# Transformer layer: cross-attention, relative-position self-attention and ternary-weight feed-forward

A Trainium2 kernel in raw Bass, and a series of changes to it. Each change is traced through the code, then its result is given.

The kernel first runs cross-attention over a long context, two batches at a time. It then runs a dense phase over tiles of 128 rows, in which `dense(t, c1, c2, c3)` overlaps three stages of neighbouring tiles: projections and relative scores of tile `t`, attention of tile `t - 1`, feed-forward of tile `t - 2`. The tensor engine writes PSUM banks such as `ws`, `wr`, `ww`, `u_ps` and the halves of `scores_ps`, and the scalar and vector engines copy results out. GpSimd computes powers, low parts and bias sums, and the sync queue issues DMAs, among them a store and reload through `skew` that shifts the relative scores. Counting semaphores order the engines: a signalling instruction adds one and a DMA sixteen, and in the dense phase most consumers wait for a count that grows with the tile number.

## The inputs

The reference program's inputs, by name, type and shape:

~~~text
x: float32 [16, 64, 512]
ctx_768: float32 [16, 1601, 384]
L0_xattn_ln1_g: float32 [512]
L0_xattn_ln1_b: float32 [512]
L0_xattn_ln2_g: float32 [384]
L0_xattn_ln2_b: float32 [384]
L0_xattn_Wq: float32 [512, 512]
L0_xattn_bq: float32 [512]
L0_xattn_Wk: float32 [384, 512]
L0_xattn_bk: float32 [512]
L0_xattn_Wv: float32 [384, 512]
L0_xattn_bv: float32 [512]
L0_xattn_Wo: float32 [512, 512]
L0_xattn_bo: float32 [512]
L0_attn_Wq: float32 [512, 512]
L0_attn_bq: float32 [512]
L0_attn_Wk: float32 [512, 512]
L0_attn_bk: float32 [512]
L0_attn_Wv: float32 [512, 512]
L0_attn_bv: float32 [512]
L0_attn_Wo: float32 [512, 512]
L0_attn_bo: float32 [512]
L0_attn_rel_emb: float32 [1023, 32]
L0_ffn_W1: float32 [2048, 512]
L0_ffn_b1: float32 [2048]
L0_ffn_W2: float32 [512, 2048]
L0_ffn_b2: float32 [512]
~~~

## The kernel

This version passes the check below. Parts that the changes do not touch are left out, as marked.

~~~python
from contextlib import ExitStack
import concourse.bass as bass
from concourse import mybir
F32 = mybir.dt.float32
F16 = mybir.dt.float16
BF16 = mybir.dt.bfloat16
ALU = mybir.AluOpType
ACT = mybir.ActivationFunctionType
AX = mybir.AxisListType
P = 128
def build_program(nc, A, out, dump=None):
    B, L, D = A["x"].shape
    _, S, DC = A["ctx_768"].shape
    E = A["L0_xattn_Wq"].shape[1]
    ROWS = B * L
    NT = ROWS // P
    KD, KC, KE = D // P, DC // P, E // P
    FT = S // P
    TAIL = S - FT * P
    NJ = FT + 1
    GROUPS = [range(0, 4), range(4, 9), range(9, NJ)]
    NG = len(GROUPS)
    GROUP_OF = {j: g for g, js in enumerate(GROUPS) for j in js}
    BANKT = 512 // L
    SCALE = float(E) ** -0.5
    EPS = 1e-5
    ctx = ExitStack()
    with ctx:
        def sb(name, shape, dt=F32, stack=ctx):
            return stack.enter_context(nc.sbuf_tensor(name, shape, dt))
        def sem(name):
            return ctx.enter_context(nc.semaphore(name))
        bank = [ctx.enter_context(nc.psum_tensor(f"bank{i}", [P, 512], F32)) for i in range(2)]
        scores_ps = [ctx.enter_context(nc.psum_tensor(f"scores_ps{i}", [P, 1024], F32)) for i in range(2)]
        u_ps = ctx.enter_context(nc.psum_tensor("u_ps", [P, 512], F32))
        max_ps = ctx.enter_context(nc.psum_tensor("max_ps", [P, 512], F32))
        ones_f = sb("ones_f", [P, P])
        ident_f = sb("ident_f", [P, P])
        ident_h = sb("ident_h", [P, P], F16)
        ones_h = sb("ones_h", [P, P], F16)
        minus_half = sb("minus_half", [P, 16])
        x_sb = sb("x_sb", [P, NT, D])
        VEC = {}
        rows = 0
        for key, n in (("xattn_ln1_g", KD), ("xattn_ln1_b", KD), ("xattn_bq", KE), ("xattn_bk", KE),
                       ("xattn_ln2_g", KC), ("xattn_ln2_b", KC), ("xattn_bv", KE), ("attn_bq", KD),
# ... lines 47 to 49 left out
        NVEC = rows
        vec = sb("vec", [P, NVEC])
        vec_s = sb("vec_s", [P, NVEC])
        def cols(key, c):
            return vec_s[:, VEC[key][0] + c:VEC[key][0] + c + 1]
        def col(key, c):
            return vec[:, VEC[key][0] + c:VEC[key][0] + c + 1]
# ... lines 57 to 63 left out
        AREA = 173 * 1024 + 288
# ... lines 65 to 86 left out
        DENSE_KEPT = at
# ... lines 88 to 96 left out
        F = A["L0_ffn_b1"].shape[0]
        KF = F // P
        H = D // A["L0_attn_rel_emb"].shape[1]
        DH = D // H
        HC = P // DH
        HP = H // 2
        REL = 2 * L
        MAXP = (A["L0_attn_rel_emb"].shape[0] + 1) // 2
# ... lines 105 to 111 left out
        DENSE_BIG = at
        WPIECE = 4 * F // 4
        wsum_raw, _ = carve(0, [P, 4, WPIECE])
        def pair(shape, dt=F32):
            nonlocal at
            v0, at = carve(at, shape, dt)
            v1, at = carve(at, shape, dt)
            return [v0, v1]
        NPART = 3
# ... lines 121 to 180 left out
            wraw[i], at = carve(at, [P, WPIECE])
        wraw += early_wraw
        def sm(a, n=1):
            return small[:, a:a + n]
        STAT1, MV1, VE1, RS1, STAT2, MV2, VE2, RS2 = 0, 6, 8, 9, 10, 16, 18, 19
        WSUM, WSCALE, WTHR, WNTHR, BMAX, FS, FINV, BEXP = 20, 28, 30, 32, 39, 40, 41, 42
        ksc = sm(48, KD)
        skew = nc.dram_tensor("skew", (P, H * REL), F32, kind="Internal").ap()
        ws, wr, ww = bank[0], bank[1], max_ps
        gbank = [scores_ps[1][:, 0:512], scores_ps[1][:, 512:1024]]
        names = """consts_ready ident_ready vec_loaded vec_T vec_ready wq_loaded wk_loaded
            ln_stat ln_aggr ln_var ln_rstd ln_done xT_ready yT_out prep_ps prep_out uc_ready a_fp32 a_part
            xvo_loaded wo_ps wo_out sel_ready raw_tail_zero bn_done aggr_done var_ready negmu_ready rstd_ready nb_ready xn_done hi_ready lo_ready
            tp_ready evac_done score_done max_a max_b max_tail max_all maxT_ready maxq_ready maxbc_ready maxbc_copied
            sub_done exp_done ph_ready pl_ready pv_done rz_ready c_ready out_stored
            dense_loaded rows_loaded abv_loaded zeros_done rel_ps rel_step ab_step wsum_done wthr_ready neg_done ter_done turned_w_ps turned_w
            small_done
            c2_ready o_ps o_taken yT_ps yT_taken q2_ps q2_taken k2_ps k2_taken v2_ps v2_taken
            g_ps g_taken g_stored r_loaded s_ps s_step clip_done radd_done rowmax_done rowsub_done rowexp_done rowsum_done
            inv_step pn_done pt_ps pt_taken ctx_ps ctx_taken ao_ps ao_taken zT_ps zh_taken zT_taken f_ps gelu_done
            gh_ready gl_ready0 gl_ready1 out_ps out_ready x1_step st1 ag1 va1 rs1 y_ready st2 ag2 va2 rs2 z_ready xb_ready
            xb2_ready stored ab2_step""".split()
        s = {n: sem(n) for n in names}
        raw_loaded = [[sem(f"raw_loaded{u}{g}") for g in range(NG)] for u in range(2)]
        x_loaded = [sem(f"x_loaded{h}") for h in range(2)]
        wsum_loaded = [sem(f"wsum_loaded{i}") for i in range(4)]
        wraw_loaded = [sem(f"wraw_loaded{i}") for i in range(4)]
        acur_loaded = [sem(f"acur_loaded{u}") for u in range(2)]
        ctx_in = A["ctx_768"]
        NAF = NPART * (KC + 1)
        tb = [scores_ps[0][:, 0:512], scores_ps[0][:, 512:1024], scores_ps[1][:, 0:512], scores_ps[1][:, 512:1024]]
        xb3 = [bank[0], bank[1], max_ps]
        OUT_WKT = KE
        OUT_WQT = OUT_WKT + KE
        OUT_S = OUT_WQT + KE
        OUT_T = OUT_S + KE
        OUT_QK = OUT_T + KD
        OUT_UC = OUT_QK + 1
        OUT_C = OUT_UC + 1
        XVO_TURNED, XVO_ROW = KE, KE + KC + 1
        WO_OUT = KE
        XVO_EARLY = KE + 2
        EXTRA = {0: ("fold", 0, tb[2], ("a_fp32", KC + 1)),
                 2: ("fold", 1, tb[3], ("a_fp32", KC + 1)),
                 4: ("xvo", XVO_EARLY, u_ps, ("wo_out", WO_OUT + XVO_EARLY - 2)),
                 6: ("fold", 2, tb[2], ("a_fp32", NAF + 1)),
                 8: ("xvo", XVO_EARLY + 1, tb[3], ("a_fp32", NAF + 2)),
                 10: ("fold", 3, u_ps, ("wo_out", WO_OUT + XVO_EARLY)),
                 12: ("xvo", XVO_EARLY + 2, tb[2], ("a_fp32", NAF + 3))}
        FBANK = [wr, ww, wr, ww]
        TURN_AT = [{"k": [0], "relative": [1, 2], "values": [3]},
                   {"scores": [4], "xattn_o": [5], "y_turn": [6], "q": [7], "k": [8], "relative": [9], "att_turn": [10, 11],
                    "values": [12], "att_values": [13], "att_o": [14, 15]}]
        W_BUF = [0, 1, 2, 3, 0, 1, 0, 1]
        W_BEFORE = {4: 0, 5: 1, 6: 4, 7: 5}
        NW = 8
        def w_piece(i):
            if i < NW // 2:
                return A["L0_ffn_W1"].rearrange("(c p) e -> p c e", p=P)[:, 4 * i:4 * i + 4, :]
            return A["L0_ffn_W2"].rearrange("(c p) e -> p c e", p=P)[:, i - 4:i - 3, :]
        def before(k, u):
            return (k, 0) if u == 1 else (k - 1, 1)
        def after(k, u):
            return (k, 1) if u == 0 else (k + 1, 0)
        def turned(u, j):
            return bank[(u + j) % 2][:, 0:KC * P].bitcast(F16).rearrange("p (h c k) -> p h c k", h=2, c=KC)
        PV_AT = {j: (2, [j + 5]) for j in range(8)}
        PV_AT |= {9: (1, [0, 1]), 10: (1, [2]), 11: (1, [3]), 12: (1, [4])}
        def back(k, u, d):
            return (k, u) if d == 0 else back(*before(k, u), d - 1)
        def at_least(eng, semaphore, value):
            if not (isinstance(value, int) and value <= 0):
                eng.wait_ge(semaphore, value)
        def wait_alone(eng, semaphore, value):
            eng.wait_ge(s["ident_ready"], 1)
            eng.wait_ge(semaphore, value)
        out_rows = out.rearrange("b l d -> (b l) d")
        def rows(t):
            return slice(t * P, (t + 1) * P) if isinstance(t, int) else bass.ds(t * P, P)
        def tile(t):
            return x_sb[:, t, :] if isinstance(t, int) else x_sb[:, bass.ds(t, 1), :].squeeze(1)
# ... lines 262 to 272 left out
        def _(sp):
# ... lines 274 to 295 left out
            def load_a(n, u):
                sp.dma_start(acur[u][:, :, :], a_all[:, n, :, :] if isinstance(n, int) else
                             a_all[:, bass.ds(n, 1), :, :].squeeze(1)).then_inc(acur_loaded[u], 16)
            sp.wait_ge(s["a_part"], NAF)
            load_a(0, 0)
            load_a(1, 1)
            def load_next(k, u, between=None):
                for g in range(NG):
                    wait_alone(sp, s["lo_ready"], NJ * 2 * k + NJ * u + GROUPS[g][-1] + 1)
# ... lines 305 to 309 left out
            def load_for_sum(i):
                if i >= 4:
                    sp.wait_ge(s["wsum_done"], i - 3)
                src = w_piece(i)
                sp.dma_start(wsum_raw[:, i % 4, :].rearrange("p (c e) -> p c e", c=src.shape[1]), src).then_inc(wsum_loaded[i % 4], 16)
# ... lines 315 to 321 left out
            for h in range(HC):
                sp.dma_start(rel_rows[:, h, :], A["L0_attn_rel_emb"][first_rel:first_rel + REL, :]).then_inc(s["rows_loaded"], 16)
            for dst, key in ((xbo, "xattn_bo"), (abo, "attn_bo"), (fb2, "ffn_b2")):
                sp.dma_start(dst, A["L0_" + key].partition_broadcast(P)).then_inc(s["rows_loaded"], 16)
            def more_for_sum(g):
                load_for_sum(4 + g)
                if g == NG - 1:
                    load_for_sum(NW - 1)
# ... lines 330 to 338 left out
            def load_w(i):
                if i in W_BEFORE:
                    sp.wait_ge(s["ter_done"], W_BEFORE[i] + 1)
                src = w_piece(i)
                sp.dma_start(wraw[W_BUF[i]].rearrange("p (c e) -> p c e", c=src.shape[1]), src).then_inc(wraw_loaded[W_BUF[i]], 16)
            for i in range(4):
                load_w(i)
            sp.wait_ge(s["xb_ready"], 1)
            sp.dma_start(abv, A["L0_attn_bv"].partition_broadcast(P)).then_inc(s["abv_loaded"], 16)
            for i in range(4, 6):
                load_w(i)
            def skew_store(t):
                at_least(sp, s["radd_done"], t)
                sp.wait_ge(s["g_taken"], KD * (t + 1))
                sp.dma_start(skew, gs.rearrange("p h r -> p (h r)")).then_inc(s["g_stored"], 16)
            def skew_load(t):
                sp.wait_ge(s["g_stored"], 16 * (t + 1))
                for v in range(2):
                    src = bass.AP(tensor=skew.tensor, offset=v * L * H * REL + L - 1, ap=[[H * REL - 1, L], [REL, H], [1, L]])
                    sp.dma_start(rsk[v * L:(v + 1) * L, :, :], src).then_inc(s["r_loaded"], 16)
            def store(t):
                wait_alone(sp, s["out_ready"], t + 1)
                sp.dma_start(out_rows[rows(t), :], ot).then_inc(s["stored"], 16)
            def dense(t, c1, c2, c3):
                if c1:
                    skew_store(t)
# ... lines 365 to 373 left out
        def _(pool):
# ... lines 375 to 396 left out
            def low_part(k, u, j):
                n = 2 * k + u
                m = P if j < FT else TAIL
                pool.wait_ge(s["hi_ready"], NJ * n + j + 1)
                pool.tensor_tensor(xl[u][0:m, j, :], raw[u][0:m, j, :], xh[u][0:m, j, :], ALU.subtract).then_inc(s["lo_ready"], 1)
            def p_low(k, u):
                n = 2 * k + u
                pool.wait_ge(s["ph_ready"], n + 1)
                pool.tensor_tensor(pl[u][:, :, :], pf[u][:, :, :], ph[u][:, :, :], ALU.subtract).then_inc(s["pl_ready"], 1)
# ... lines 406 to 425 left out
            def pw(a, b, t, var, done):
                pool.wait_ge(s[var], t + 1)
                pool.tensor_tensor(sm(b), sm(a), minus_half[:, 0:1], ALU.pow).then_inc(s[done], 1)
            pool.wait_ge(s["c_ready"], B)
            pool.affine_select(out=anti_f[:, :], in_=ones_f[:, :], compare_op=ALU.is_equal, fill=0.0, base=-(P - 1),
                               pattern=[[1, P]], channel_multiplier=1).then_inc(s["rel_step"], 1)
            pool.wait_ge(s["rel_step"], 1)
            pool.wait_ge(s["rows_loaded"], 16 * (HC + 3))
            pool.tensor_tensor(xbo, xbo, xvo_bias, ALU.add).then_inc(s["xb_ready"], 1)
            pool.wait_ge(s["xb_ready"], 1)
            def with_bias(ts):
                for t in ts:
                    pool.tensor_tensor(x_sb[:, t, :], x_sb[:, t, :], xbo, ALU.add).then_inc(s["xb_ready"], 1)
            with_bias([0])
            pool.memset(kbd, 0.0).then_inc(s["zeros_done"], 1)
            pool.memset(vbd, 0.0).then_inc(s["zeros_done"], 1)
            def dense(t, c1, c2, c3):
                if c1:
                    pw(VE1, RS1, t, "va1", "rs1")
                if isinstance(t, int) and t == 0:
                    with_bias(range(1, NT))
                if c2:
                    pw(VE2, RS2, t - 1, "va2", "rs2")
# ... lines 449 to 453 left out
        def _(act):
            act.wait_ge(s["ident_ready"], 1)
            act.copy(ident_h[:, :], ident_f[:, :]).then_inc(s["ident_ready"], 1)
            act.copy(ones_h[:, :], ones_f[:, :]).then_inc(s["ident_ready"], 1)
            act.wait_ge(s["vec_ready"], 2)
            for e in range(KE):
                act.wait_ge(s["prep_ps"], e + 1)
                act.copy(wkT[:, e, 0:DC], tb[e][:, 0:DC]).then_inc(s["prep_out"], 1)
            for e in range(KE):
                act.wait_ge(s["prep_ps"], KE + e + 1)
                act.copy(wqT[:, e, :], tb[e]).then_inc(s["prep_out"], 1)
            act.wait_ge(s["prep_ps"], 2 * KE + 2)
            for e in range(KE):
# ... lines 467 to 470 left out
            for c in range(KD):
                act.wait_ge(s["prep_ps"], 2 * KE + 3 + c)
                act.activation(wqk[:, c, :], tb[c][:, 0:DC + 1], ACT.Identity, bias=0.0, scale=col("xattn_ln1_g", c)).then_inc(s["prep_out"], 1)
            act.wait_ge(s["prep_ps"], 2 * KE + KD + 4)
            act.copy(u_const[:, :], u_ps[:, 8:8 + KC]).then_inc(s["prep_out"], 1)
            act.copy(c_const[:, :], u_ps[:, 16:17]).then_inc(s["prep_out"], 1)
            def rows_out(h):
                for t in range(NT // 2 * h, NT // 2 * (h + 1)):
                    act.wait_ge(s["xT_ready"], t + 1)
                    act.copy(yT_all[:, :, t * P:(t + 1) * P], xb3[t % 3][:, :].rearrange("p (c r) -> p c r", c=KD)).then_inc(s["yT_out"], 1)
            def parts_out(h, part, cs=range(KC + 1)):
                HB = 512 // L
                for c in cs:
                    act.wait_ge(s["a_fp32"], NAF * h + (KC + 1) * part + c + 1)
                    if c < KC:
                        dst = a_all[:, h * HB:(h + 1) * HB, KC * part + c, :]
                        act.copy(dst, a_f[:, c, :].rearrange("p (b l) -> p b l", l=L)).then_inc(s["a_part"], 1)
                    else:
                        r = slice((0, 64, 96)[part], P)
                        act.copy(a_all[r, h * HB:(h + 1) * HB, NPART * KC, :],
                                 a_f[r, c, :].rearrange("p (b l) -> p b l", l=L)).then_inc(s["a_part"], 1)
            def xvo_out(i, src):
# ... lines 493 to 496 left out
                elif i <= XVO_TURNED:
                    act.copy(wvT[:, i - 1, :], src[:, 0:DC]).then_inc(s["wo_out"], 1)
                elif i < XVO_ROW:
                    m = i - XVO_TURNED - 1
                    act.activation(xwvo[:, m, :], src[:, :], ACT.Identity, bias=0.0, scale=col("xattn_ln2_g", m)).then_inc(s["wo_out"], 1)
                else:
                    act.copy(xvo_bias, src[:, :]).then_inc(s["wo_out"], 1)
            rows_out(0)
            rows_out(1)
# ... lines 506 to 511 left out
            def norm(k, u, j):
                n = 2 * k + u
                m = P if j < FT else TAIL
                act.wait_ge(s["nb_ready"], NG * n + GROUP_OF[j] + 1)
                act.activation(raw[u][0:m, j, :], raw[u][0:m, j, :], ACT.Identity, bias=nb[u][0:m, j:j + 1],
                               scale=rs[u][0:m, j:j + 1]).then_inc(s["xn_done"], 1)
            def high_part(k, u, j):
                n = 2 * k + u
                m = P if j < FT else TAIL
                act.wait_ge(s["xn_done"], NJ * n + j + 1)
                at_least(act, s["pv_done"], NJ * (n - 2) + j + 1 if not isinstance(n, int) or n >= 2 else 0)
                act.copy(xh[u][0:m, j, :], raw[u][0:m, j, :]).then_inc(s["hi_ready"], 1)
            def exps(k, u):
                n = 2 * k + u
                act.wait_ge(s["sub_done"], n + 1)
                act.activation(pf[u][:, :, :], pf[u][:, :, :], ACT.Exp, bias=0.0, scale=1.0).then_inc(s["exp_done"], 1)
            def p_high(k, u):
                n = 2 * k + u
                act.wait_ge(s["exp_done"], n + 1)
                act.copy(ph[u][:, :, :], pf[u][:, :, :]).then_inc(s["ph_ready"], 1)
            def magnitudes(i):
                act.wait_ge(wsum_loaded[i % 4], 16 * (i // 4 + 1))
                act.activation(wsum_raw[:, i % 4, :], wsum_raw[:, i % 4, :], ACT.Abs, bias=0.0, scale=1.0,
                               accum_out=sm(WSUM + i)).then_inc(s["wsum_done"], 1)
            def step(k, u, first=False, extra=None):
                for j in range(NJ):
                    norm(k, u, j)
# ... lines 539 to 576 left out
            def row_exp(t):
                act.wait_ge(s["rowsub_done"], t + 1)
                act.activation(psb, ssb, ACT.Exp, bias=0.0, scale=1.0).then_inc(s["rowexp_done"], 1)
            def pt_out(t):
                for i in range(2):
                    act.wait_ge(s["pt_ps"], 2 * t + i + 1)
                    at_least(act, s["ctx_ps"], 2 * t)
                    act.copy(ptT[:, 4 * i:4 * i + 4, :].rearrange("p a b -> p (a b)"), gbank[i]).then_inc(s["pt_taken"], 1)
            def yT_out(t):
                act.wait_ge(s["yT_ps"], t + 1)
                at_least(act, s["v2_ps"], t)
                act.copy(yT.rearrange("p a b -> p (a b)"), ws[:, :]).then_inc(s["yT_taken"], 1)
            def q_out(t):
                act.wait_ge(s["q2_ps"], t + 1)
                for m in range(KD):
                    act.activation(q2T[:, m, :], wr[:, m * P:(m + 1) * P], ACT.Identity, bias=col("attn_bq", m), scale=1.0).then_inc(s["q2_taken"], 1)
            def k_out(t):
                if isinstance(t, int) and t == 0:
                    act.wait_ge(s["zeros_done"], 2)
                    act.wait_ge(s["small_done"], 1)
                act.wait_ge(s["k2_ps"], t + 1)
                for m in range(KD):
                    for h in range(HC):
                        act.activation(kbd[h * DH:(h + 1) * DH, m, :, h, :],
                                       ww[h * DH:(h + 1) * DH, m * P:(m + 1) * P].rearrange("p (b j) -> p b j", b=2), ACT.Identity,
                                       bias=ksc[h * DH:(h + 1) * DH, m:m + 1], scale=DH ** -0.5).then_inc(s["k2_taken"], 1)
            def g_out(t, cs):
                for c in cs:
                    act.wait_ge(s["g_ps"], KD * t + c + 1)
                    if c == cs[0]:
                        at_least(act, s["g_stored"], 16 * t)
                    act.copy(gs[:, HC * c:HC * (c + 1), :].rearrange("p a b -> p (a b)"), gbank[c % 2]).then_inc(s["g_taken"], 1)
            def z_out(t):
                act.wait_ge(s["zT_ps"], t + 1)
                at_least(act, s["f_ps"], 4 * t)
                act.copy(zh.rearrange("p a b -> p (a b)"), ww[:, :]).then_inc(s["zh_taken"], 1)
            def turned_out(t, place):
                if not isinstance(t, int) or t > 1:
                    return
                for g in TURN_AT[t].get(place, []):
                    act.wait_ge(s["turned_w_ps"], g + 1)
                    i, half = g // 2, g % 2
                    src = u_ps[:, :].bitcast(F16)
                    if i < NW // 2:
                        act.copy(w1T[:, 2 * half:2 * half + 2, 4 * i * P:4 * (i + 1) * P], src.rearrange("p (o f) -> p o f", o=2)).then_inc(s["turned_w"], 1)
                    else:
                        act.copy(w2T[:, 8 * half:8 * half + 8, (i - 4) * P:(i - 3) * P], src.rearrange("p (f o) -> p f o", f=8)).then_inc(s["turned_w"], 1)
            def dense(t, c1, c2, c3):
                turned_out(t, "scores")
# ... lines 626 to 632 left out
                if c3:
                    gelus(t - 2, [3])
                if c2:
                    row_exp(t - 1)
                if c1:
                    q_out(t)
                    turned_out(t, "q")
                    k_out(t)
                    turned_out(t, "k")
                    g_out(t, range(KD))
                turned_out(t, "relative")
                if c2:
                    pt_out(t - 1)
                for place in ("att_turn", "values", "att_values", "att_o"):
                    turned_out(t, place)
            run_dense(act, dense)
        @block.tensor
        def _(pe):
            pe.wait_ge(s["ident_ready"], 3)
# ... lines 652 to 717 left out
            def extra(j):
                kind, i, dst, (readers, count) = EXTRA[j]
                pe.wait_ge(s[readers], count)
                if kind == "fold":
                    fold(1, i, dst)
# ... lines 723 to 765 left out
            def turn_max(k, u):
                pe.wait_ge(s["max_all"], 2 * k + u + 1)
                pe.transpose(max_ps[:, 0:P], mx[:, :], ident_f[:, :]).then_inc(s["maxT_ready"], 1)
            def spread_max(k, u):
                pe.wait_ge(s["maxq_ready"], 2 * k + u + 1)
                pe.matmul(max_ps[:, P:P + L], mq[:, 0:1].to_broadcast([L, P]), ident_f[0:L, 0:L], start=True,
                          stop=True).then_inc(s["maxbc_ready"], 1)
# ... lines 773 to 818 left out
            def small_sums():
                pe.wait_ge(s["rel_step"], 1)
                pe.wait_ge(s["rows_loaded"], 16 * (HC + 3))
                pe.matmul(wr[:, 0:REL], rel_rows.rearrange("r h d -> r (h d)"), anti_f[:, :], start=True, stop=True).then_inc(s["rel_ps"], 1)
                pe.wait_ge(s["wsum_done"], NW)
                pe.matmul(ww[:, 0:NW], ones_f[:, :], sm(WSUM, NW), start=True, stop=True).then_inc(s["rel_ps"], 1)
                pe.wait_ge(s["ab_step"], 1)
                pe.transpose(gbank[0][0:1, 0:P], sm(BMAX), ident_f[:, :]).then_inc(s["rel_ps"], 1)
                pe.wait_ge(s["ab_step"], 2)
                pe.matmul(gbank[1][:, 0:2], ones_f[0:1, :], small[0:1, 44:46], start=True, stop=True).then_inc(s["rel_ps"], 1)
            def turn_w(t, place):
                if not isinstance(t, int) or t > 1:
                    return
                for g in TURN_AT[t].get(place, []):
                    i, half = g // 2, g % 2
                    pe.wait_ge(s["ter_done"], i + 1)
                    at_least(pe, s["turned_w"], g)
                    for b in range(8):
                        at = (b % 4) * D + (2 * half + b // 4) * P if i < NW // 2 else (8 * half + b) * P
                        ins = pe.transpose(u_ps[:, b * P // 2:(b + 1) * P // 2].bitcast(F16), wter[i % 3][:, at:at + P], ident_h[:, :])
                    ins.then_inc(s["turned_w_ps"], 1)
            def xattn_o(t):
                pe.wait_ge(s["c2_ready"], t + 1)
                at_least(pe, s["ao_taken"], t - 1)
                for c in range(KC):
                    ins = pe.matmul(ws[:, :], c2T[:, c, :], xwvo[:, c, :], start=(c == 0), stop=(c == KC - 1))
                ins.then_inc(s["o_ps"], 1)
            def att_scores(t):
                pe.wait_ge(s["k2_taken"], KD * HC * (t + 1))
                pe.wait_ge(s["q2_taken"], KD * (t + 1))
                at_least(pe, s["ctx_taken"], 4 * t)
                for c in range(KD):
                    for v in range(2):
                        ins = pe.matmul(scores_ps[0][v * L:(v + 1) * L, c * HC * L:(c + 1) * HC * L], q2T[:, c, v * L:(v + 1) * L],
                                        kbd[:, c, v, :, :].rearrange("p h j -> p (h j)"), start=True, stop=True)
                ins.then_inc(s["s_ps"], 1)
            def ffn_in(t, f4s):
                for f4 in f4s:
                    if f4 == 0:
                        pe.wait_ge(s["zT_taken"], t + 1)
                    if f4 >= 2:
                        pe.wait_ge(s["gelu_done"], KF * t + 4 * (f4 - 1))
                    for f in range(4):
                        for c in range(KD):
                            for z in (zh, zl):
                                ins = pe.matmul(FBANK[f4][:, f * P:(f + 1) * P], w1T[:, c, (4 * f4 + f) * P:(4 * f4 + f + 1) * P], z[:, c, :],
                                                start=(c == 0 and z is zh), stop=(c == KD - 1 and z is zl))
                    ins.then_inc(s["f_ps"], 1)
            def att_turn(t):
                pe.wait_ge(s["pn_done"], t + 1)
                for i in range(2):
                    for q in range(4):
                        hp = 4 * i + q
                        ins = pe.transpose(gbank[i][:, q * P:(q + 1) * P], psb[:, 2 * hp:2 * hp + 2, :].rearrange("p a b -> p (a b)"), ident_f[:, :])
                    ins.then_inc(s["pt_ps"], 1)
            def y_turn(t):
                pe.wait_ge(s["y_ready"], t + 1)
                for c in range(KD):
                    ins = pe.transpose(ws[:, c * P:(c + 1) * P], yn[:, c * P:(c + 1) * P], ident_f[:, :])
                ins.then_inc(s["yT_ps"], 1)
            def ffn_out(t, half):
                pe.wait_ge(s["gl_ready%d" % half], t + 1)
                if half == 0:
                    at_least(pe, s["out_ready"], t)
                for f in range(KF // 2 * half, KF // 2 * (half + 1)):
                    for g in (gh, gl):
                        ins = pe.matmul(u_ps[:, :], g[:, f, :], w2T[:, f, :], start=(f == 0 and g is gh), stop=(f == KF - 1 and g is gl))
                if half == 1:
                    ins.then_inc(s["out_ps"], 1)
            def att_values(t):
                pe.wait_ge(s["pt_taken"], 2 * (t + 1))
                pe.wait_ge(s["v2_taken"], 4 * (t + 1))
                for i in range(2):
# ... lines 892 to 895 left out
                    ins.then_inc(s["ctx_ps"], 1)
            def q_or_k(t, dst, w, done, c3):
                pe.wait_ge(s["yT_taken"], t + 1)
                if c3:
# ... lines 900 to 903 left out
                ins.then_inc(s[done], 1)
            def att_o(t):
                pe.wait_ge(s["ctx_taken"], 4 * (t + 1))
                for c in range(KD):
                    ins = pe.matmul(ws[:, :], ctxT[:, c, :], awo[:, c, :], start=(c == 0), stop=(c == KD - 1))
                ins.then_inc(s["ao_ps"], 1)
            def relative(t):
                pe.wait_ge(s["q2_taken"], KD * (t + 1))
                at_least(pe, s["pt_taken"], 2 * (t - 1))
                for c in range(KD):
                    if c >= 2:
                        pe.wait_ge(s["g_taken"], KD * t + c - 1)
                    pe.matmul(gbank[c % 2], q2T[:, c, :], relbd.rearrange("p h r -> p (h r)"), start=True, stop=True).then_inc(s["g_ps"], 1)
            def values(t):
                pe.wait_ge(s["q2_taken"], KD * (t + 1))
                for c in range(KD):
                    ins = pe.matmul(wr[:, :], yT[:, c, :], awv[:, c, :], start=(c == 0), stop=(c == KD - 1))
                ins.then_inc(s["v2_ps"], 1)
            def z_turn(t):
                pe.wait_ge(s["z_ready"], t + 1)
                for c in range(KD):
                    ins = pe.transpose(ww[:, c * P:(c + 1) * P], zn[:, c * P:(c + 1) * P], ident_f[:, :])
                ins.then_inc(s["zT_ps"], 1)
            def dense(t, c1, c2, c3):
                if c2:
                    att_scores(t - 1)
                turn_w(t, "scores")
                if c3:
                    z_turn(t - 2)
                if c1:
                    xattn_o(t)
                if isinstance(t, int) and t == 0:
                    small_sums()
                turn_w(t, "xattn_o")
                if c3:
                    if isinstance(t, int) and t == 2:
                        pe.wait_ge(s["turned_w"], 2 * NW)
                    ffn_in(t - 2, range(3))
                if c1:
                    pe.wait_ge(s["o_taken"], t + 1)
                    y_turn(t)
                turn_w(t, "y_turn")
                if c3:
                    ffn_in(t - 2, [3])
                if c1:
                    if isinstance(t, int) and t == 0:
                        pe.wait_ge(s["small_done"], 1)
                    at_least(pe, s["v2_taken"], 4 * t)
                    q_or_k(t, wr, awq, "q2_ps", c3)
                    turn_w(t, "q")
                    q_or_k(t, ww, awk, "k2_ps", c3)
                    turn_w(t, "k")
                if c3:
                    ffn_out(t - 2, 0)
                if c1 and not c3:
                    values(t)
                if c1:
                    relative(t)
                turn_w(t, "relative")
                if c2:
                    if c1:
                        pe.wait_ge(s["g_taken"], KD * (t + 1))
                    att_turn(t - 1)
                turn_w(t, "att_turn")
                if c1 and c3:
                    values(t)
                turn_w(t, "values")
                if c2:
                    att_values(t - 1)
                turn_w(t, "att_values")
                if c3:
                    ffn_out(t - 2, 1)
                if c2:
                    att_o(t - 1)
# ... lines 978 to 980 left out
        def _(dve):
            def stats(k, u, j):
                m, g = P if j < FT else TAIL, GROUP_OF[j]
                if j == GROUPS[g][0]:
                    dve.wait_ge(raw_loaded[u][g], (32 if g == NG - 1 else 16) * (k + 1))
                dve.bn_stats(st[u][0:m, j, :], raw[u][0:m, j, :]).then_inc(s["bn_done"], 1)
# ... lines 987 to 993 left out
            def variances(k, u, g):
                n, js = 2 * k + u, GROUPS[g]
                sl = slice(js[0], js[-1] + 1)
                dve.wait_ge(s["aggr_done"], NJ * n + js[-1] + 1)
                dve.tensor_scalar(nb[u][:, sl], mv[u][:, sl, 0], -1.0, None, ALU.mult).then_inc(s["negmu_ready"], 1)
                dve.tensor_scalar(ve[u][:, sl], mv[u][:, sl, 1], EPS, None, ALU.add).then_inc(s["var_ready"], 1)
            def early_stats():
                dve.wait_ge(s["raw_tail_zero"], 3)
                for j in range(NJ - 1):
                    stats(0, 0, j)
                for j in range(NJ - 2):
                    gather(0, 0, j)
            dve.wait_ge(s["vec_T"], 1)
            dve.tensor_copy(vec[:, :], max_ps[:, 0:NVEC]).then_inc(s["vec_ready"], 1)
            dve.tensor_scalar(vec_s[:, :], max_ps[:, 0:NVEC], SCALE, None, ALU.mult).then_inc(s["vec_ready"], 1)
            dve.memset(mx[:, L:P], 0.0).then_inc(s["raw_tail_zero"], 1)
            for u in range(2):
                dve.memset(mv[u][:, :, :], 1.0).then_inc(s["raw_tail_zero"], 1)
            def row_stats(i, h):
# ... lines 1013 to 1023 left out
                dve.wait_ge(s["ln_aggr"], NT * i + half[-1] + 1)
                dve.tensor_scalar(ln_ve[:, half[0]:half[-1] + 1], ln_mv[:, half[0]:half[-1] + 1, 1], EPS, None, ALU.add).then_inc(s["ln_var"], 1)
            def row_norm(i, h):
                src = (x_sb, y)[i]
                dve.wait_ge(s["ln_rstd"], 2 * i + h + 1)
                for t in range(NT // 2 * h, NT // 2 * (h + 1)):
                    dve.tensor_scalar(y[:, t, :], src[:, t, :], ln_mv[:, t, 0:1], ln_r[:, t:t + 1], ALU.subtract,
                                      ALU.mult).then_inc(s["ln_done"], 1)
# ... lines 1032 to 1048 left out
            def leave(h, part, cs=range(KC + 1)):
                HB = 512 // L
# ... lines 1051 to 1067 left out
            def tiles_of(u, lo, hi):
                return scores_ps[u][:, lo * L:hi * L].rearrange("p (t q) -> p q t", q=L)
            def max_first(k, u):
                n = 2 * k + u
                dve.wait_ge(s["score_done"], NJ * n + BANKT)
                dve.tensor_reduce(mxa[:, :], tiles_of(u, 0, BANKT), AX.X, ALU.max).then_inc(s["max_a"], 1)
            def max_rest(k, u):
# ... lines 1075 to 1077 left out
                dve.wait_ge(s["max_b"], n + 1)
                dve.tensor_tensor(mxb[0:TAIL, :], mxb[0:TAIL, :], scores_ps[u][0:TAIL, FT * L:NJ * L], ALU.max).then_inc(s["max_tail"], 1)
                dve.wait_ge(s["max_tail"], n + 1)
                dve.wait_ge(s["max_a"], n + 1)
                dve.tensor_tensor(mx[:, 0:L], mxa[:, :], mxb[:, :], ALU.max).then_inc(s["max_all"], 1)
            def max_of_query(k, u):
                n = 2 * k + u
                dve.wait_ge(s["maxT_ready"], n + 1)
                dve.tensor_reduce(mq[:, :], max_ps[0:L, 0:P], AX.X, ALU.max).then_inc(s["maxq_ready"], 1)
            def copy_max(k, u):
                n = 2 * k + u
                dve.wait_ge(s["maxbc_ready"], n + 1)
                dve.tensor_copy(mbc[:, :], max_ps[:, P:P + L]).then_inc(s["maxbc_copied"], 1)
# ... lines 1091 to 1135 left out
            K = B // 2 - 1
# ... lines 1137 to 1143 left out
            def link2(ins):
                chain[0] += 1
                ins.then_inc(s["ab2_step"], 1)
                dve.wait_ge(s["ab2_step"], chain[0])
            def small_values():
                dve.wait_ge(s["rel_ps"], 3)
                dve.tensor_reduce(small[0:1, 44:45], gbank[0][0:1, 0:P], AX.X, ALU.max).then_inc(s["inv_step"], 1)
                dve.tensor_reduce(small[0:1, 45:46], gbank[0][0:1, 0:P], AX.X, ALU.max).then_inc(s["inv_step"], 1)
                dve.wait_ge(s["inv_step"], 2)
                dve.tensor_scalar(ksc[:, :], vec[:, VEC["attn_bk"][0]:VEC["attn_bk"][0] + KD], DH ** -0.5, None, ALU.mult).then_inc(s["ab_step"], 1)
                for w in range(2):
                    link2(dve.tensor_reduce(sm(WSCALE + w), ww[:, NW // 2 * w:NW // 2 * (w + 1)], AX.X, ALU.add))
                link2(dve.tensor_scalar(sm(WTHR, 2), sm(WSCALE, 2), 1.0 / (F * D), 1e-8, ALU.mult, ALU.max))
                dve.tensor_scalar(sm(WNTHR, 2), sm(WTHR, 2), -0.5, None, ALU.mult).then_inc(s["wthr_ready"], 1)
                dve.wait_ge(s["wthr_ready"], 1)
                dve.tensor_scalar(sm(WTHR, 2), sm(WTHR, 2), 0.5, None, ALU.mult).then_inc(s["wthr_ready"], 1)
                dve.wait_ge(s["rel_ps"], 4)
                INT = mybir.dt.int32
                link2(dve.tensor_scalar(sm(BEXP), gbank[1][:, 0:1], float(D), None, ALU.add))
                link2(dve.tensor_scalar(sm(BEXP).bitcast(INT), sm(BEXP).bitcast(INT), 0x7F800000, None, ALU.bitwise_and))
                link2(dve.tensor_scalar(sm(FS).bitcast(INT), sm(BEXP).bitcast(INT), -1.0, float((127 + 14 + 127) << 23), ALU.mult, ALU.add))
                link2(dve.tensor_scalar(sm(FINV).bitcast(INT), sm(BEXP).bitcast(INT), 1.0, float(-(14 << 23)), ALU.mult, ALU.add))
                link2(dve.memset(relbd, 0.0))
                for h in range(HC - 1):
                    link2(dve.tensor_copy(relbd[h * DH:(h + 1) * DH, h, :], wr[h * DH:(h + 1) * DH, 0:REL]))
                dve.tensor_copy(relbd[(HC - 1) * DH:, HC - 1, :], wr[(HC - 1) * DH:, 0:REL]).then_inc(s["small_done"], 1)
            def ternary(i):
                dve.wait_ge(s["wthr_ready"], 2)
                dve.wait_ge(wraw_loaded[W_BUF[i]], 16 * (W_BUF[:i + 1].count(W_BUF[i])))
                at_least(dve, s["ter_done"], i)
                dve.tensor_scalar(wneg, wraw[W_BUF[i]], sm(WNTHR + i // 4), None, ALU.is_lt).then_inc(s["neg_done"], 1)
                dve.wait_ge(s["neg_done"], i + 1)
                at_least(dve, s["turned_w_ps"], 2 * (i - 2))
                dve.scalar_tensor_tensor(out=wter[i % 3], in0=wraw[W_BUF[i]], scalar=sm(WTHR + i // 4), in1=wneg, op0=ALU.is_gt,
                                         op1=ALU.subtract).then_inc(s["ter_done"], 1)
            dve.wait_ge(s["c_ready"], B)
            dve.wait_ge(s["pl_ready"], B)
            dve.tensor_reduce(sm(BMAX), vec[:, VEC["ffn_b1"][0]:VEC["ffn_b1"][0] + KF], AX.X, ALU.max, apply_absolute_value=True).then_inc(s["ab_step"], 1)
            def c2(t):
                at_least(dve, s["o_ps"], t)
                src = cT[:, :, t * P:(t + 1) * P] if isinstance(t, int) else cT[:, :, bass.ds(t * P, P)]
                dve.tensor_copy(c2T, src).then_inc(s["c2_ready"], 1)
            def layer_norm(t, src, dst, stat, mvc, vec_, rsc, names):
                a, b, c_, d_, e_ = names
                dve.bn_stats(sm(stat, 6), src).then_inc(s[a], 1)
                wait_alone(dve, s[a], t + 1)
                dve.bn_aggr(sm(mvc, 2), sm(stat, 6)).then_inc(s[b], 1)
                dve.wait_ge(s[b], t + 1)
                dve.tensor_scalar(sm(vec_), sm(mvc + 1), EPS, None, ALU.add).then_inc(s[c_], 1)
                dve.wait_ge(s[d_], t + 1)
                dve.tensor_scalar(dst, src, sm(mvc), sm(rsc), ALU.subtract, ALU.mult).then_inc(s[e_], 1)
            def softmax_a(t):
                dve.wait_ge(s["s_ps"], t + 1)
                at_least(dve, s["rowexp_done"], t)
                dve.tensor_scalar(ssb.rearrange("p a b -> p (a b)"), scores_ps[0][:, :], 1e5, -1e5, ALU.min, ALU.max).then_inc(s["clip_done"], 1)
                dve.wait_ge(s["clip_done"], t + 1)
                dve.wait_ge(s["r_loaded"], 32 * (t + 1))
                dve.tensor_tensor(ssb, ssb, rsk, ALU.add).then_inc(s["radd_done"], 1)
# ... lines 1202 to 1209 left out
                def lk(ins, i):
                    ins.then_inc(s["s_step"], 1)
                    dve.wait_ge(s["s_step"], 5 * t + i)
# ... lines 1213 to 1232 left out
            def gelu_parts(t, half):
                sl = slice(KF // 2 * half, KF // 2 * (half + 1))
                dve.wait_ge(s["gelu_done"], KF * t + KF // 2 * (half + 1))
                if half == 0:
                    at_least(dve, s["out_ps"], t)
                dve.tensor_scalar(gh[:, sl, :], gf[:, sl, :], sm(FS), None, ALU.mult).then_inc(s["gh_ready"], 1)
                dve.wait_ge(s["gh_ready"], 2 * t + half + 1)
                dve.scalar_tensor_tensor(out=gl[:, sl, :], in0=gf[:, sl, :], scalar=sm(FS), in1=gh[:, sl, :], op0=ALU.mult,
# ... lines 1241 to 1257 left out
            def z_low(t):
                dve.wait_ge(s["zh_taken"], t + 1)
                dve.tensor_tensor(zl.rearrange("p a b -> p (a b)"), ww[:, :], zh.rearrange("p a b -> p (a b)"), ALU.subtract).then_inc(s["zT_taken"], 1)
            def result(t):
                dve.wait_ge(s["out_ps"], t + 1)
                dve.wait_ge(s["xb2_ready"], t + 1)
                at_least(dve, s["stored"], 16 * t)
                dve.scalar_tensor_tensor(out=ot, in0=u_ps[:, :], scalar=sm(FINV), in1=xb2, op0=ALU.mult, op1=ALU.add).then_inc(s["out_ready"], 1)
            def dense(t, c1, c2_, c3):
                first = t if isinstance(t, int) and t < 2 else None
                if c3:
# ... lines 1269 to 1306 left out
def kernel(**inputs):
# ... lines 1308 to 1313 left out
    for name, a in inputs.items():
        a = _np.ascontiguousarray(a)
        arrays[f"in_{name}_dram"] = a
        args[name] = nc.dram_tensor(f"in_{name}_dram", a.shape, _mybir.dt.from_np(a.dtype), kind="ExternalInput").ap()
    out = nc.dram_tensor("out_dram", inputs["x"].shape, _mybir.dt.float32, kind="ExternalOutput").ap()
# ... lines 1319 to 1321 left out
~~~

## The check

Each version is built for the chip and then run in the instruction-level simulator with its race detector on. The run must end, and the outputs must be finite and agree with the reference within bounds. A version can fail by a data race (a PSUM bank conflict among them), a semaphore race, a deadlock, NaN or inf, wrong values, a read of memory that it has not written, or a refusal by the build. The simulator fills memory that was never written with NaN and refuses most reads of bytes that still belong to an earlier tile.

## Change 1, to the kernel above

This one passes the check and is taken as given; a later change starts from it.

~~~diff
--- before.py
+++ after.py
@@ -349,7 +349,7 @@
                 load_w(i)
             def skew_store(t):
                 at_least(sp, s["radd_done"], t)
-                sp.wait_ge(s["g_taken"], KD * (t + 1))
+                sp.wait_ge(s["g_taken"], HC * (t + 1))
                 sp.dma_start(skew, gs.rearrange("p h r -> p (h r)")).then_inc(s["g_stored"], 16)
             def skew_load(t):
                 sp.wait_ge(s["g_stored"], 16 * (t + 1))
~~~

## Change 2, to the kernel above

This one passes the check and is taken as given; a later change starts from it.

~~~diff
--- before.py
+++ after.py
@@ -962,7 +962,7 @@
                 turn_w(t, "relative")
                 if c2:
                     if c1:
-                        pe.wait_ge(s["g_taken"], KD * (t + 1))
+                        pe.wait_ge(s["g_taken"], HC * (t + 1))
                     att_turn(t - 1)
                 turn_w(t, "att_turn")
                 if c1 and c3:
~~~

## Change 3, to the kernel above

This one passes the check and is taken as given; a later change starts from it.

~~~diff
--- before.py
+++ after.py
@@ -915,7 +915,6 @@
                         pe.wait_ge(s["g_taken"], KD * t + c - 1)
                     pe.matmul(gbank[c % 2], q2T[:, c, :], relbd.rearrange("p h r -> p (h r)"), start=True, stop=True).then_inc(s["g_ps"], 1)
             def values(t):
-                pe.wait_ge(s["q2_taken"], KD * (t + 1))
                 for c in range(KD):
                     ins = pe.matmul(wr[:, :], yT[:, c, :], awv[:, c, :], start=(c == 0), stop=(c == KD - 1))
                 ins.then_inc(s["v2_ps"], 1)
@@ -928,14 +927,13 @@
                 if c2:
                     att_scores(t - 1)
                 turn_w(t, "scores")
-                if c3:
-                    z_turn(t - 2)
                 if c1:
                     xattn_o(t)
                 if isinstance(t, int) and t == 0:
                     small_sums()
                 turn_w(t, "xattn_o")
                 if c3:
+                    z_turn(t - 2)
                     if isinstance(t, int) and t == 2:
                         pe.wait_ge(s["turned_w"], 2 * NW)
                     ffn_in(t - 2, range(3))
@@ -955,8 +953,6 @@
                     turn_w(t, "k")
                 if c3:
                     ffn_out(t - 2, 0)
-                if c1 and not c3:
-                    values(t)
                 if c1:
                     relative(t)
                 turn_w(t, "relative")
@@ -965,7 +961,7 @@
                         pe.wait_ge(s["g_taken"], KD * (t + 1))
                     att_turn(t - 1)
                 turn_w(t, "att_turn")
-                if c1 and c3:
+                if c1:
                     values(t)
                 turn_w(t, "values")
                 if c2:
~~~

## Change 4, on top of change 1

~~~diff
--- before.py
+++ after.py
@@ -34,6 +34,7 @@
         scores_ps = [ctx.enter_context(nc.psum_tensor(f"scores_ps{i}", [P, 1024], F32)) for i in range(2)]
         u_ps = ctx.enter_context(nc.psum_tensor("u_ps", [P, 512], F32))
         max_ps = ctx.enter_context(nc.psum_tensor("max_ps", [P, 512], F32))
+        tb = [scores_ps[0][:, 0:512], scores_ps[0][:, 512:1024], scores_ps[1][:, 0:512], scores_ps[1][:, 512:1024]]
         ones_f = sb("ones_f", [P, P])
         ident_f = sb("ident_f", [P, P])
         ident_h = sb("ident_h", [P, P], F16)
@@ -187,6 +188,7 @@
         ksc = sm(48, KD)
         skew = nc.dram_tensor("skew", (P, H * REL), F32, kind="Internal").ap()
         ws, wr, ww = bank[0], bank[1], max_ps
+        rel_bank = [tb[2], tb[3], tb[0], tb[1]]
         gbank = [scores_ps[1][:, 0:512], scores_ps[1][:, 512:1024]]
         names = """consts_ready ident_ready vec_loaded vec_T vec_ready wq_loaded wk_loaded
             ln_stat ln_aggr ln_var ln_rstd ln_done xT_ready yT_out prep_ps prep_out uc_ready a_fp32 a_part
@@ -208,7 +210,6 @@
         acur_loaded = [sem(f"acur_loaded{u}") for u in range(2)]
         ctx_in = A["ctx_768"]
         NAF = NPART * (KC + 1)
-        tb = [scores_ps[0][:, 0:512], scores_ps[0][:, 512:1024], scores_ps[1][:, 0:512], scores_ps[1][:, 512:1024]]
         xb3 = [bank[0], bank[1], max_ps]
         OUT_WKT = KE
         OUT_WQT = OUT_WKT + KE
@@ -600,12 +601,12 @@
                         act.activation(kbd[h * DH:(h + 1) * DH, m, :, h, :],
                                        ww[h * DH:(h + 1) * DH, m * P:(m + 1) * P].rearrange("p (b j) -> p b j", b=2), ACT.Identity,
                                        bias=ksc[h * DH:(h + 1) * DH, m:m + 1], scale=DH ** -0.5).then_inc(s["k2_taken"], 1)
-            def g_out(t, cs):
-                for c in cs:
-                    act.wait_ge(s["g_ps"], KD * t + c + 1)
-                    if c == cs[0]:
-                        at_least(act, s["g_stored"], 16 * t)
-                    act.copy(gs[:, HC * c:HC * (c + 1), :].rearrange("p a b -> p (a b)"), gbank[c % 2]).then_inc(s["g_taken"], 1)
+            def g_out(t):
+                act.wait_ge(s["g_ps"], HC * (t + 1))
+                at_least(act, s["g_stored"], 16 * t)
+                g4 = gs.rearrange("p (c h) r -> p c h r", h=HC)
+                for h in range(HC):
+                    act.copy(g4[:, :, h, :], rel_bank[h][:, :].rearrange("p (c r) -> p c r", r=REL)).then_inc(s["g_taken"], 1)
             def z_out(t):
                 act.wait_ge(s["zT_ps"], t + 1)
                 at_least(act, s["f_ps"], 4 * t)
@@ -639,7 +640,7 @@
                     turned_out(t, "q")
                     k_out(t)
                     turned_out(t, "k")
-                    g_out(t, range(KD))
+                    g_out(t)
                 turned_out(t, "relative")
                 if c2:
                     pt_out(t - 1)
@@ -913,7 +914,10 @@
                 for c in range(KD):
                     if c >= 2:
                         pe.wait_ge(s["g_taken"], KD * t + c - 1)
-                    pe.matmul(gbank[c % 2], q2T[:, c, :], relbd.rearrange("p h r -> p (h r)"), start=True, stop=True).then_inc(s["g_ps"], 1)
+                    for h in range(HC):
+                        r = slice(h * DH, (h + 1) * DH)
+                        ins = pe.matmul(gbank[c % 2][:, h * REL:(h + 1) * REL], q2T[r, c, :], relbd[r, h, :], start=True, stop=True)
+                    ins.then_inc(s["g_ps"], 1)
             def values(t):
                 pe.wait_ge(s["q2_taken"], KD * (t + 1))
                 for c in range(KD):
~~~

The change makes `g_out` copy one head per bank from `rel_bank` after a single `g_ps` wait, and splits each matmul of `relative` by head within `gbank[c % 2]`. Two things are to be checked: whether `g_ps` can reach `HC * (t + 1)` given the `g_taken` waits in `relative`, and whether the columns `g_out` reads from `rel_bank[h]` are those `relative` wrote for that head.

`relative` raises `g_ps` once per chunk `c`, and from `c = 2` on it first runs `pe.wait_ge(s["g_taken"], KD * t + c - 1)`. `g_out` now copies nothing before `g_ps` is `HC * (t + 1)`, four for tile 0. After chunks 0 and 1 `g_ps` is 2, chunk 2 needs one copy, and the copy needs four products. That circle is real, but it closes only at `c = 2`.

`relative` lays a chunk in `gbank[c % 2]` with columns by head, while `g_out` reads `rel_bank[h]` with columns by chunk. `rel_bank[2]` and `rel_bank[3]` are halves of `scores_ps[0]`, which `relative` never writes. This too lies behind chunk 2.

At `c = 0` the loop over `h` issues matmuls whose operands start at partition 0 for `h = 0` and 32 for `h = 1`, since `DH` is 32. Both write `gbank[0]`, 128 columns each on all 128 partitions, with no wait between them. The Trainium skill's PSUM page says that different row tiles may not write one bank at once and that software must order them. These two writes race before any `g_taken` wait is reached.

Verdict: it fails with a data race.

Result: the version failed with a data race.

~~~text
PsumBankConflict: PSUM bank conflict (core 0): PE WRITE(scores_ps1) and the earlier PE WRITE(scores_ps1) both use PSUM bank 4, partitions 0-31, and nothing orders them: the earlier instruction is PE instruction #6969 and engine PE is only synchronized with PE instructions through #6940. PSUM collision: two Tensor Engine matmuls from different row tiles (stationary operands at SBUF partitions 0 and 32, tiling mode 32x128) write the same PSUM bank quadrant (partitions 0-127 and 0-127) without ordering. The PE array runs different row tiles of one tiling mode concurrently; on trn2 this is NRT error 1004 (PSUM_COLLISION) at 4 or more fp32 columns per matmul and silently wrong sums at 1-2 columns. Order the two with a semaphore wait, or put them on different banks. (neuron-cc's scheduler fences such pairs, in a pass concourse does not run; Tile serializes the accesses to each PSUM bank.)
[cut]
~~~

## Change 5, on top of change 3

~~~diff
--- before.py
+++ after.py
@@ -228,7 +228,7 @@
                  10: ("fold", 3, u_ps, ("wo_out", WO_OUT + XVO_EARLY)),
                  12: ("xvo", XVO_EARLY + 2, tb[2], ("a_fp32", NAF + 3))}
         FBANK = [wr, ww, wr, ww]
-        TURN_AT = [{"k": [0], "relative": [1, 2], "values": [3]},
+        TURN_AT = [{"k": [0], "relative": [1], "values": [2, 3]},
                    {"scores": [4], "xattn_o": [5], "y_turn": [6], "q": [7], "k": [8], "relative": [9], "att_turn": [10, 11],
                     "values": [12], "att_values": [13], "att_o": [14, 15]}]
         W_BUF = [0, 1, 2, 3, 0, 1, 0, 1]
@@ -1166,7 +1166,6 @@
             def ternary(i):
                 dve.wait_ge(s["wthr_ready"], 2)
                 dve.wait_ge(wraw_loaded[W_BUF[i]], 16 * (W_BUF[:i + 1].count(W_BUF[i])))
-                at_least(dve, s["ter_done"], i)
                 dve.tensor_scalar(wneg, wraw[W_BUF[i]], sm(WNTHR + i // 4), None, ALU.is_lt).then_inc(s["neg_done"], 1)
                 dve.wait_ge(s["neg_done"], i + 1)
                 at_least(dve, s["turned_w_ps"], 2 * (i - 2))
~~~

The change moves weight group 2 of the first tile from `"relative"` to `"values"` in `TURN_AT` and removes the `ter_done` wait at the start of `ternary`. Two things are to be checked: whether `wneg` is overwritten only after the preceding `scalar_tensor_tensor` has read it, and whether `turn_w` and `turned_out` can meet their `turned_w` and `turned_w_ps` waits with group 2 at its new place.

`ternary` keeps its mask in `wneg`, which carries no index. In `ternary(0)` the `tensor_scalar` writes it and raises `neg_done` to 1; the `scalar_tensor_tensor` then reads it as `in1` and raises `ter_done` to 1. `ternary(1)` waits for `wthr_ready` at 2, already met, and for `wraw_loaded[1]` at 16. That count comes from `load_w(1)`, and 1 is no key of `W_BEFORE`, so the load waits for no `ter_done` either.

The next instruction overwrites all `WPIECE` columns of `wneg`. The earlier wait on `neg_done` was met before the reading instruction began, so it says nothing about the end of that read. Being queued in order on the vector engine is issue order; the Trainium skill's VectorE page says the gap between two operations is no data-visibility fence. The write races with the read.

Group 2 itself is in order. `turn_w` and `turned_out` both still take groups 0, 1, 2, 3; group 2 needs `turned_w` at 2 from the copies of groups 0 and 1, and its own copy needs `turned_w_ps` at 3.

Verdict: it fails with a data race.

Result: the version failed with a data race.

~~~text
RaceCondition: Single-core race (core 0)
WRITE(area) without proper synchronization with prior op READ(area) which is DVE instruction #973, but this WRITE is only synchronized with DVE instructions through #972.
Prior Instruction I-7679 : DVE TensorScalarPtr wait:S[neg_done]>=1 out=[dt.float16@area_set+69776:[[88720, 128], [1, 2048]]] in=[dt.float32@area_set+40008:[[44360, 128], [1, 2048]], dt.float32@area_set+12966:[[44360, 128], [1, 1]], dt.float16@area_set+67728:[[88720, 128], [1, 2048]]] op0=AluOpType.is_gt reverse0=False op1=AluOpType.subtract reverse1=False apply_transpose=False is_tensor_scalar_addr=False is_scalar_tensor_tensor=True is_tensor_tensor_scan=False negate_second_output=False  update:S[ter_done]++1
[cut]
~~~

## Change 6, on top of change 2

~~~diff
--- before.py
+++ after.py
@@ -34,6 +34,7 @@
         scores_ps = [ctx.enter_context(nc.psum_tensor(f"scores_ps{i}", [P, 1024], F32)) for i in range(2)]
         u_ps = ctx.enter_context(nc.psum_tensor("u_ps", [P, 512], F32))
         max_ps = ctx.enter_context(nc.psum_tensor("max_ps", [P, 512], F32))
+        tb = [scores_ps[0][:, 0:512], scores_ps[0][:, 512:1024], scores_ps[1][:, 0:512], scores_ps[1][:, 512:1024]]
         ones_f = sb("ones_f", [P, P])
         ident_f = sb("ident_f", [P, P])
         ident_h = sb("ident_h", [P, P], F16)
@@ -187,6 +188,7 @@
         ksc = sm(48, KD)
         skew = nc.dram_tensor("skew", (P, H * REL), F32, kind="Internal").ap()
         ws, wr, ww = bank[0], bank[1], max_ps
+        rel_bank = [tb[2], tb[3], tb[0], tb[1]]
         gbank = [scores_ps[1][:, 0:512], scores_ps[1][:, 512:1024]]
         names = """consts_ready ident_ready vec_loaded vec_T vec_ready wq_loaded wk_loaded
             ln_stat ln_aggr ln_var ln_rstd ln_done xT_ready yT_out prep_ps prep_out uc_ready a_fp32 a_part
@@ -208,7 +210,6 @@
         acur_loaded = [sem(f"acur_loaded{u}") for u in range(2)]
         ctx_in = A["ctx_768"]
         NAF = NPART * (KC + 1)
-        tb = [scores_ps[0][:, 0:512], scores_ps[0][:, 512:1024], scores_ps[1][:, 0:512], scores_ps[1][:, 512:1024]]
         xb3 = [bank[0], bank[1], max_ps]
         OUT_WKT = KE
         OUT_WQT = OUT_WKT + KE
@@ -349,7 +350,7 @@
                 load_w(i)
             def skew_store(t):
                 at_least(sp, s["radd_done"], t)
-                sp.wait_ge(s["g_taken"], KD * (t + 1))
+                sp.wait_ge(s["g_taken"], HC * (t + 1))
                 sp.dma_start(skew, gs.rearrange("p h r -> p (h r)")).then_inc(s["g_stored"], 16)
             def skew_load(t):
                 sp.wait_ge(s["g_stored"], 16 * (t + 1))
@@ -600,12 +601,12 @@
                         act.activation(kbd[h * DH:(h + 1) * DH, m, :, h, :],
                                        ww[h * DH:(h + 1) * DH, m * P:(m + 1) * P].rearrange("p (b j) -> p b j", b=2), ACT.Identity,
                                        bias=ksc[h * DH:(h + 1) * DH, m:m + 1], scale=DH ** -0.5).then_inc(s["k2_taken"], 1)
-            def g_out(t, cs):
-                for c in cs:
-                    act.wait_ge(s["g_ps"], KD * t + c + 1)
-                    if c == cs[0]:
-                        at_least(act, s["g_stored"], 16 * t)
-                    act.copy(gs[:, HC * c:HC * (c + 1), :].rearrange("p a b -> p (a b)"), gbank[c % 2]).then_inc(s["g_taken"], 1)
+            def g_out(t):
+                act.wait_ge(s["g_ps"], HC * (t + 1))
+                at_least(act, s["g_stored"], 16 * t)
+                g4 = gs.rearrange("p (c h) r -> p c h r", h=HC)
+                for h in range(HC):
+                    act.copy(g4[:, :, h, :], rel_bank[h][:, :].rearrange("p (c r) -> p c r", r=REL)).then_inc(s["g_taken"], 1)
             def z_out(t):
                 act.wait_ge(s["zT_ps"], t + 1)
                 at_least(act, s["f_ps"], 4 * t)
@@ -639,7 +640,7 @@
                     turned_out(t, "q")
                     k_out(t)
                     turned_out(t, "k")
-                    g_out(t, range(KD))
+                    g_out(t)
                 turned_out(t, "relative")
                 if c2:
                     pt_out(t - 1)
@@ -910,10 +911,13 @@
             def relative(t):
                 pe.wait_ge(s["q2_taken"], KD * (t + 1))
                 at_least(pe, s["pt_taken"], 2 * (t - 1))
+                at_least(pe, s["clip_done"], t)
                 for c in range(KD):
-                    if c >= 2:
-                        pe.wait_ge(s["g_taken"], KD * t + c - 1)
-                    pe.matmul(gbank[c % 2], q2T[:, c, :], relbd.rearrange("p h r -> p (h r)"), start=True, stop=True).then_inc(s["g_ps"], 1)
+                    for h in range(HC):
+                        r = slice(h * DH, (h + 1) * DH)
+                        ins = pe.matmul(rel_bank[h][:, c * REL:(c + 1) * REL], q2T[r, c, :], relbd[r, h, :], start=True, stop=True)
+                        if c == KD - 1:
+                            ins.then_inc(s["g_ps"], 1)
             def values(t):
                 pe.wait_ge(s["q2_taken"], KD * (t + 1))
                 for c in range(KD):
~~~

The change gives each head's relative product its own bank through `rel_bank`, adds a `clip_done` wait to `relative`, and counts `g_ps` and `g_taken` per head. Two things are to be checked: whether `softmax_a` has read `scores_ps[0]` before `relative` writes `rel_bank[2]` and `rel_bank[3]`, and whether `g_out` has read those banks before the next `att_scores` overwrites them, the first tile included.

The clip in `softmax_a(t - 1)` reads `scores_ps[0]` into `ssb` and raises `clip_done` to `t`. `relative(t)` runs `at_least(pe, s["clip_done"], t)` before its first matmul, so the scores have been read. The wait closes no circle: the scalar engine issues `row_exp(t - 1)`, which reads the clipped `ssb`, before `q_out(t)`, and `relative` already waits for that `q2_taken`.

`g_ps` rises once per head at `c == KD - 1`, so `g_out` starts after all 16 matmuls, and its four copies bring `g_taken` to `HC * (t + 1)`. From tile 1 on the tensor engine waits for that count before `att_turn(t - 1)`, ahead of `att_scores(t)`. In tile 0, without `c2`, group 2 of `turn_w(0, "relative")` waits for `turned_w` at 2. The copy that raises it stands behind `g_out(0)` on the scalar queue, which the Trainium skill's PSUM page calls strict FIFO.

Inside `relative`, each of the four row tiles writes its own bank `rel_bank[h]`, so no two row tiles meet in one bank.

Verdict: it passes the check.

Result: the version passed the check.
